# A change to a kernel

A Trainium2 kernel in raw Bass. Each change is traced through the code before it is run; then its result is given, and at the end why.

## The inputs

From the reference program:

~~~python
kernel_name = 'mk_early_fusion_d2_tok_img1024_r4_2afa81'
~~~

The reference program's inputs, by name, type and shape:

~~~text
x: float32 [8, 256, 256, 1]
txt: float32 [8, 32, 256]
L0_tok_Wa: float32 [1024, 1]
L0_tok_ba: float32 [1]
L0_tok_Wd1: float32 [3072, 3]
L0_tok_bd1: float32 [3]
L0_tok_Wd2: float32 [12288, 3]
L0_tok_bd2: float32 [3]
L0_tok_Wd3: float32 [49152, 3]
L0_tok_bd3: float32 [3]
L0_attn_Wq: float32 [256, 256]
L0_attn_bq: float32 [256]
L0_attn_Wk: float32 [256, 256]
L0_attn_bk: float32 [256]
L0_attn_Wv: float32 [256, 256]
L0_attn_bv: float32 [256]
L0_ffn_router_weight: float32 [8, 256]
L0_ffn_correction_bias: float32 [8]
L0_ffn_w_gate: float32 [8, 256, 128]
L0_ffn_w_up: float32 [8, 256, 128]
L0_ffn_w_down: float32 [8, 128, 256]
L0_ffn_sw_gate: float32 [256, 128]
L0_ffn_sw_up: float32 [256, 128]
L0_ffn_sw_down: float32 [128, 256]
L1_attn_Wq: float32 [256, 256]
L1_attn_bq: float32 [256]
L1_attn_Wk: float32 [64, 256]
L1_attn_bk: float32 [64]
L1_attn_Wv: float32 [64, 256]
L1_attn_bv: float32 [64]
L1_attn_Wo: float32 [256, 256]
L1_attn_bo: float32 [256]
L1_ffn_gate_w: float32 [8, 256]
L1_ffn_lb_bias: float32 [8]
L1_ffn_expert_gate_w: float32 [8, 128, 256]
L1_ffn_expert_up_w: float32 [8, 128, 256]
L1_ffn_expert_down_w: float32 [8, 256, 128]
L1_ffn_shared_gate_w: float32 [256, 256]
L1_ffn_shared_up_w: float32 [256, 256]
L1_ffn_shared_down_w: float32 [256, 256]
~~~

## The kernel

This version passes the check below. Parts that the changes do not touch are left out, as marked.

~~~python
from contextlib import ExitStack
import concourse.bass as bass
from concourse import mybir
ALU = mybir.AluOpType
ACT = mybir.ActivationFunctionType
# ... lines 6 to 11 stand in the diff
RG = P // IMGS
SIDE = 256
D = 256
KC = D // P
ROWS = SIDE // RG
TXT_T = 2
NT = ROWS + TXT_T
TOK = NT * P
POS = TOK // IMGS
GT = 3
NG = NT // GT
GW = GT * P
REST = NT - GT
NPW = 6
NE = 8
LN_EPS = 1e-5
# ... lines 28 to 44 left out
WCOLS = {0: (9 * KC * P, 9 * KC * P, 9 * D), 1: (10 * KC * P, 10 * KC * P, 10 * D)}
def wait(eng, sem, value):
    if isinstance(value, int) and value <= 0:
        return
    eng.wait_ge(sem, value)
class Own:
# ... lines 51 to 55 left out
    def settle(self):
        self.eng.wait_ge(self.sem, self.base + self.n)
    def loop(self, lo, hi, per, body):
        start = self.base + self.n
        with self.eng.Fori(lo, hi) as i:
            self.base, self.n = start + (i - lo) * per, 0
            body(i)
            assert self.n == per, (self.n, per)
        self.base, self.n = start + (hi - lo) * per, 0
def build(nc, A, out):
# ... lines 66 to 75 left out
    def keep(name, shape, dt=F32):
        size = 4
        for n in shape[1:]:
            size *= n
        t = at(name, shape, dt, top[0])
        top[0] += (size + 31) // 32 * 32
        return t
    h = keep("h", [P, NT, D])
    xTh = keep("xTh", [P, KC, TOK], F32R)
    xTl = keep("xTl", [P, KC, TOK], F32R)
    ident = keep("ident", [P, P])
    same_img = keep("same_img", [P, P])
    far_mask = keep("far_mask", [P, P])
    spread = keep("spread", [P, 2, P])
    halves = keep("halves", [P, 2])
    ones = keep("ones", [P, P])
    stats = keep("stats", [P, NT, 6])
# ... lines 93 to 98 stand in the diff
    bq1 = keep("bq1", [P, 3])
    bo1 = keep("bo1", [P, D])
    cb0 = keep("cb0", [P, NE])
    lb1 = keep("lb1", [P, NE])
    rw = [keep(f"rw{x}", [P, KC, NE]) for x in range(2)]
    rwh = [keep(f"rwh{x}", [P, KC, NE], F32R) for x in range(2)]
    rwl = [keep(f"rwl{x}", [P, KC, NE], F32R) for x in range(2)]
    cmb = keep("cmb", [P, NT, 10])
    R1 = top[0]
    o = [R1]
    def seq(name, shape, dt=F32, cur=o):
        size = 4
        for n in shape[1:]:
            size *= n
        t = at(name, shape, dt, cur[0])
        cur[0] += (size + 31) // 32 * 32
        return t
# ... lines 116 to 127 left out
    o[0] = max(o[0], R1 + 2 * 3 * 10 * D * 4 + 4 * sum(WCOLS[0]))
# ... lines 129 to 131 left out
    lg = seq("lg", [P, 10])
# ... lines 133 to 139 left out
    wb = [base0 + NT * D * 4]
    qkv_raw = seq("qkv_raw", [P, 3, KC, D], cur=wb)
    qkv_h = seq("qkv_h", [P, 3, KC, D], F32R, cur=wb)
    qkv_l = seq("qkv_l", [P, 3, KC, D], F32R, cur=wb)
    assert wb[0] <= base0 + NT * D * 4 + 2 * KC * TOK * 4
    FW = 3 * 10 * D * 4
    wk = [R1 + 3 * FW]
    xwh = seq("xwh", [P, KC, GW], F32R, cur=wk)
    xwl = seq("xwl", [P, KC, GW], F32R, cur=wk)
    xn = seq("xn", [P, GT, D], cur=wk)
    qT = seq("qT", [P, KC, GW], cur=wk)
    km2 = seq("km2", [P, KC, GW], cur=wk)
    qsq = seq("qsq", [P, KC, GW], cur=wk)
    ksq = seq("ksq", [P, KC, GW], cur=wk)
    qs = seq("qs", [P, GW], cur=wk)
    ks = seq("ks", [P, GW], cur=wk)
    v_sb = seq("v_sb", [P, GT, D], cur=wk)
# ... lines 157 to 164 left out
    assert wd0_at <= R1 + 2 * FW and R1 + 2 * FW + 4 * sum(WCOLS[0]) <= wd0_end
    for L in range(2):
        n = sum(WCOLS[L])
# ... lines 168 to 171 left out
    def w_part(t, L, part):
        ne = 9 + L
        a = sum(WCOLS[L][:part])
        v = t[:, a:a + WCOLS[L][part]]
        return v.rearrange("p (e k i) -> p e k i", e=ne, k=KC) if part < 2 else v.rearrange("p (e d) -> p e d", e=ne)
    fk = [R1 + 3 * FW]
    xnc = seq("xnc", [P, 2, GT, D], cur=fk)
# ... lines 179 to 182 left out
    t2 = seq("t2", [P, NT, NE], cur=fk)
    t3 = seq("t3", [P, NT, NE], cur=fk)
    tot = seq("tot", [P, 2 * NE], cur=fk)
    hk = [fk[0]]
    sg = seq("sg", [P, 2, GW], cur=hk)
# ... lines 188 to 193 stand in the diff
    PR = seq("PR", [P, (NRA + NRB) * 3, CW], cur=k1)
    VA = [seq(f"VA{p}", [P, NKT, NGQ, 32], cur=k1) for p in range(2)]
    qf = [seq(f"qf{p}", [P, 3, POS], cur=k1) for p in range(2)]
    qh = seq("qh", [P, 3, POS], F32R, cur=k1)
    ql = seq("ql", [P, 3, POS], F32R, cur=k1)
# ... lines 199 to 201 left out
    xn1 = at("xn1", [P, 2, GT, D], F32, k1[0])
# ... lines 203 to 209 left out
    ak = [max(k1[0], o[0], wk[0], hk[0])]
    recb = at("recb", [P, NGQ, POS], F32, ak[0])
    a1raw = seq("a1raw", [P, KC, 3 * P], cur=ak)
    lgT = seq("lgT", [NE, 2, GW], cur=ak)
    assert ak[0] - 4 * NGQ * POS >= max(k1[0], o[0], wk[0], hk[0])
    xnp = at("xnp", [P, 2, GT, D], F32, ak[0])
    a1h = seq("a1h", [P, KC, 3 * P], F32R, cur=ak)
    a1l = seq("a1l", [P, KC, 3 * P], F32R, cur=ak)
    wo = seq("wo", [P, NGQ // 2, D], cur=ak)
    assert 6 * D * 4 <= 2 * KC * 3 * P * 4
    PS = ctx.enter_context(nc.psum_tensor("PS", [P, 8, 512], F32))
# ... lines 221 to 225 left out
    S = {}
    def sem(name):
        if name not in S:
            S[name] = ctx.enter_context(nc.semaphore(name))
        return S[name]
    names = """d_x0 d_x1 t_det t_T t_ev t_acc d_txt d_const d_masks d_wd d_wD d_bias d_qkv d_small d_w0 d_w10 d_w11 d_a1 d_wo d_out
        dve_own act_own pool_own var_ready std_ready
        dots_ready dots_sum wex_in wex_ready wts_ready dsc_ready img_done
# ... lines 234 to 240 stand in the diff
    for n in names:
        sem(n)
    for c in "cep":
# ... lines 244 to 250 stand in the diff
    block = ctx.enter_context(nc.Block())
    def group_ps(bank):
        return PS[:, bank:bank + 2, :].rearrange("p b (t c) -> p (b t) c", t=2)[:, 0:GT, :]
    def img(t, i):
        return t.rearrange("p (j c) -> p j c", j=NT)[:, :, ds(i * RG, RG)]
# ... lines 256 to 278 left out
    def _(sp):
        for n in range(2):
            sp.dma_start(x_in[:, n * 8:n * 8 + 8, :], A["x"][:, n * 8:n * 8 + 8, :]).then_inc(s[f"d_x{n}"], 16)
        for n, t in enumerate((ident, same_img, far_mask)):
# ... lines 283 to 291 left out
        sp.dma_start(bv0[:, :], A["bv0"].broadcast_to([P, D])).then_inc(s["d_small"], 16)
        sp.dma_start(bq1[:, :], A["bq1"]).then_inc(s["d_small"], 16)
        sp.dma_start(bo1[:, :], A["bo1"].broadcast_to([P, D])).then_inc(s["d_small"], 16)
        sp.dma_start(cb0[:, :], A["cb0"].broadcast_to([P, NE])).then_inc(s["d_small"], 16)
        sp.dma_start(lb1[:, :], A["lb1"].broadcast_to([P, NE])).then_inc(s["d_small"], 16)
        for L in range(2):
# ... lines 298 to 321 left out
        sp.wait_ge(s["e_const"], 2)
# ... lines 323 to 344 left out
        half = sum(WCOLS[1]) // 2
        for n in range(2):
            sp.dma_start(W_raw[1][:, n * half:(n + 1) * half], A["w1"][:, n * half:(n + 1) * half]).then_inc(s[f"d_w1{n}"], 16)
        with sp.Fori(0, NG) as g:
            sp.wait_ge(s["f1_acc"], 10 * (g + 1))
            sp.dma_start(out[:, ds(g * GT, GT), :], h[:, ds(g * GT, GT), :]).then_inc(s["d_out"], 16)
        sp.wait_ge(s["d_out"], 16 * NG)
    @block.gpsimd
    def _(pool):
        own = Own(pool, s["pool_own"])
        nc.gpsimd.memset(ones[:, :], 1.0).then_inc(s["const_pool"], 1)
        nc.gpsimd.memset(unit[:, :], 1.0).then_inc(s["const_pool"], 1)
        nc.gpsimd.memset(cmb[:, :, :], 1.0).then_inc(s["const_pool"], 1)
        pool.wait_ge(s["const_pool"], 3)
        pool.wait_ge(s["qkv_hi"], 1)
        nc.gpsimd.tensor_tensor(qkv_l[:, :, :, :], qkv_raw[:, :, :, :], qkv_h[:, :, :, :].bitcast(F32), ALU.subtract).then_inc(s["qkv_split"], 1)
        pool.wait_ge(s["d_small"], 16 * 8)
        pool.wait_ge(s["qkv_hi"], 2)
        for L in range(2):
            nc.gpsimd.tensor_tensor(rwl[L][:, :, :], rw[L][:, :, :], rwh[L][:, :, :].bitcast(F32), ALU.subtract).then_inc(s["rw_split0"], 1)
        n0 = sum(WCOLS[0]) // NG
        def l0(i):
            pool.wait_ge(s["b_aqk"], 2 * i + 1)
            wait(pool, s["b_d2"], i)
            nc.gpsimd.tensor_tensor(qs[:, :], qsq[:, 0], qsq[:, 1], ALU.add)
            pool.wait_ge(s["b_aqk"], 2 * i + 2)
            nc.gpsimd.tensor_tensor(ks[:, :], ksq[:, 0], ksq[:, 1], ALU.add).then_inc(s["b_qs"], 1)
            pool.wait_ge(s["b_xn"], i + 1)
            for t in range(GT):
                nc.gpsimd.tensor_tensor(h[:, ds(i * GT + t, 1), :].squeeze(1), h[:, ds(i * GT + t, 1), :].squeeze(1), bv0[:, :], ALU.add).then_inc(s["b_hb"], 1)
            pool.wait_ge(s["w_hi0"], i + 1)
            nc.gpsimd.tensor_tensor(W_l[0][:, ds(i * n0, n0)], W_raw[0][:, ds(i * n0, n0)], W_h[0][:, ds(i * n0, n0)].bitcast(F32), ALU.subtract).then_inc(s["w_split0"], 1)
        l0(0)
        with pool.Fori(1, NG) as i:
            l0(i)
        pool.wait_ge(s["e_a1h"], 1)
        nc.gpsimd.tensor_tensor(a1l[:, :, :], a1raw[:, :, :], a1h[:, :, :].bitcast(F32), ALU.subtract).then_inc(s["e_a1"], 1)
        pool.wait_ge(s["f0_acc"], NG * 9)
        nc.gpsimd.memset(neg1[:, :], -1.0).then_inc(s["e_const"], 1)
        nc.gpsimd.memset(MX[:, :, :], 0.0).then_inc(s["e_const"], 1)
        def low_halves(i):
            for m in range(3):
# ... lines 387 to 389 left out
                nc.gpsimd.tensor_tensor(ql[:, m], qf[i % 2][:, m], qh[:, m].bitcast(F32), ALU.subtract).then_inc(s["e_split"], 1)
# ... lines 391 to 396 left out
            own(nc.gpsimd.memset(VA[p][0:KT, :, 1::2, 0:1], 1.0))
        own(nc.gpsimd.memset(recb[:, :, :], 0.0))
        own.settle()
        pool.sem_inc(s["e_const"], 1)
        low_halves(1)
# ... lines 402 to 408 stand in the diff
            pool.wait_ge(s["e_y"], i + 1)
            for q in range(NGQ // 2):
                nc.gpsimd.tensor_tensor(img(yT[:, q, :], i), recb[:, 2 * q, :].rearrange("p (j c) -> p j c", j=NT),
                                        recb[:, 2 * q + 1, :].rearrange("p (j c) -> p j c", j=NT), ALU.add).then_inc(s["e_yt"], 1)
        for it in range(1, IMGS + 3):
# ... lines 414 to 417 left out
            if 3 <= it < 6:
                for j in range((it - 3) * NG, (it - 2) * NG):
                    nc.gpsimd.tensor_tensor(h[:, j, :], h[:, j, :], bo1[:, :], ALU.add).then_inc(s["e_bo"], 1)
        pool.wait_ge(s["e_yl"], (NGQ + 2) * NLATE)
        n1 = sum(WCOLS[1]) // NG
        for g in range(NPW):
            z = slice(g * n1, g * n1 + n1)
            pool.wait_ge(s["w_hi1"], g + 1)
            nc.gpsimd.tensor_tensor(W_l[1][:, z], W_raw[1][:, z], W_h[1][:, z].bitcast(F32), ALU.subtract).then_inc(s["w_split1"], 1)
    @block.scalar
    def _(act):
        A_ = nc.scalar.activation
        for j in range(NCK // 4):
            act.wait_ge(s["t_T"], j + 1)
            A_(detT[:, j * 4 * P:(j + 1) * 4 * P], PS[:, j, :], ACT.Copy).then_inc(s["t_ev"], 1)
        act.wait_ge(s["d_qkv"], 16)
        A_(qkv_h[:, :, :, :], qkv_raw[:, :, :, :], ACT.Copy).then_inc(s["qkv_hi"], 1)
        act.wait_ge(s["d_small"], 16 * 8)
        A_(rwh[0][:, :, :], rw[0][:, :, :], ACT.Copy)
        A_(rwh[1][:, :, :], rw[1][:, :, :], ACT.Copy).then_inc(s["qkv_hi"], 1)
        act.wait_ge(s["wex_in"], 1)
        A_(wex[:, 0:9], wex[:, 0:9], ACT.Exp)
        A_(wex[:, 9:10], lg[:, 9:10], ACT.Exp, scale=-1.0).then_inc(s["wex_ready"], 1)
        act.wait_ge(s["wts_ready"], 1)
        for n in (2, 1, 0):
            c = 3 * (2 - n) + 2
            A_(dsc[n][:, :, :], det[n][:, 2], ACT.Copy, scale=wts[:, c:c + 1]).then_inc(s["dsc_ready"], 1)
        roots = [0]
        def std(a, n):
            roots[0] += 1
            act.wait_ge(s["var_ready"], roots[0])
            A_(rstd[:, a:a + n], mt[:, 0, a:a + n], ACT.Sqrt).then_inc(s["std_ready"], 1)
        std(0, GT)
        n0 = sum(WCOLS[0]) // NG
        def ln_hi(i):
            act.wait_ge(s["b_T"], i + 1)
            wait(act, s["b_v"], i)
            A_(xwh[:, :, :].rearrange("p k (t c) -> p t k c", t=GT), group_ps(2).rearrange("p t (k c) -> p t k c", k=KC), ACT.Copy).then_inc(s["b_hi"], 1)
        def l0(i, prev, cur, nxt):
            if cur:
                wait(act, s["b_qs"], i)
                act.wait_ge(s["b_dqk"], 2 * i + 1)
                A_(qsq[:, :, :], qT[:, :, :], ACT.Square).then_inc(s["b_aqk"], 1)
            if prev:
                act.wait_ge(s["b_pt"], i)
                wait(act, s["b_av"], i - 1)
                A_(PT[:, :, :], PS[:, 7, 0:GW].rearrange("p (t c) -> p t c", t=GT), ACT.Copy).then_inc(s["b_ptev"], 1)
            if cur:
                act.wait_ge(s["b_dqk"], 2 * i + 2)
                A_(ksq[:, :, :], km2[:, :, :], ACT.Square, scale=0.5).then_inc(s["b_aqk"], 1)
                act.wait_ge(s["b_v"], i + 1)
                wait(act, s["b_av"], i)
                A_(v_sb[:, :, :], group_ps(4), ACT.Copy).then_inc(s["b_vev"], 1)
            if nxt:
                ln_hi(i + 1)
            if cur:
                if isinstance(i, int) and i == 0:
                    act.wait_ge(s["d_w0"], 16)
                A_(W_h[0][:, ds(i * n0, n0)], W_raw[0][:, ds(i * n0, n0)], ACT.Copy).then_inc(s["w_hi0"], 1)
# ... lines 477 to 479 left out
                for t in range(GT):
                    ins = A_(Pm[:, t], dm[:, t], ACT.Exp, bias=hb[:, t:t + 1], scale=-0.5, accum_out=rs[:, t:t + 1])
                ins.then_inc(s["b_exp"], 1)
        ln_hi(0)
        std(GT, REST)
        l0(0, False, True, True)
        with act.Fori(1, NG - 1) as i:
# ... lines 487 to 489 left out
        std(0, REST)
        def high(c, g, bank):
            act.wait_ge(s[f"{c}_T"], g + 1)
            A_(xTh[:, :, ds(g * GW, GW)].rearrange("p k (t c) -> p t k c", t=GT), group_ps(bank).rearrange("p t (k c) -> p t k c", k=KC), ACT.Copy).then_inc(s[f"{c}_hi"], 1)
        def logits(L, g, b, bank):
            act.wait_ge(s[f"f{L}_lg"], g + 1)
            A_(lgT[:, b], PS[0:NE, bank, 0:GW], ACT.Copy).then_inc(s[f"f{L}_lgT"], 1)
        def prep(c, off, L=None):
            for g in range(NG):
                high(c, g, g % 2 * 2 + off)
                if g == 1:
                    std(REST, GT)
                if L is not None and g:
                    logits(L, g - 1, (g - 1) % 2, 6)
            if L is not None:
                logits(L, NG - 1, 1, 6)
        def sigmoid(L, bank):
            if L == 0:
                act.wait_ge(s["f0_lgt"], NG)
                A_(sc[:, :, :], PS[:, bank, 0:NT * NE].rearrange("p (j e) -> p j e", e=NE), ACT.Sigmoid).then_inc(s["f0_sig"], 1)
# ... lines 510 to 518 stand in the diff
                    act.wait_ge(s[f"f{L}_gu"], n + 1)
                    A_(sg[:, b], PS[:, b, 0:GW], ACT.Silu).then_inc(s[f"f{L}_silu"], 1)
# ... lines 521 to 528 stand in the diff
        A_(a1h[:, :, :], a1raw[:, :, :], ACT.Copy).then_inc(s["e_a1h"], 1)
# ... lines 530 to 537 stand in the diff
        def high_part(i, m):
            act.wait_ge(s["e_prev"], 3 * i + m + 1)
            if m == 0:
                wait(act, s["e_oh"], 16 * i)
                wait(act, s["e_split"], 3 * i)
            A_(qh[:, m], qf[i % 2][:, m], ACT.Copy).then_inc(s["e_hi3"], 1)
        def turn(it):
            for U in range(NU):
# ... lines 546 to 548 left out
                if U - 1 == VT_U and live(it, 1):
                    i = it - 1
                    if i == 0:
                        act.wait_ge(s["e_const"], 3)
                    act.wait_ge(s["e_vt"], i + 1)
                    wait(act, s["e_avt"], (i - 1) * NAV)
                    for kt in range(NKT):
                        ins = A_(VA[i % 2][0:KT, kt, :, :].rearrange("p (a x) (b d) -> p a (x b) d", x=2, b=2)[:, :, 0:4:3, :],
                                 PS[0:KT, 7, kt * P + 64:kt * P + P].rearrange("p (a b d) -> p a b d", a=2, b=2), ACT.Copy)
                    ins.then_inc(s["e_va"], 1)
                if live(it, 2):
# ... lines 560 to 567 left out
                    A_(PR[0:KT, ca:cb + 1:cb - ca, :], PS[0:KT, b:b + 2, 0:CW], ACT.Exp).then_inc(s["e_exp"], 1)
# ... lines 569 to 593 left out
        def y_raw(i, n):
            act.wait_ge(s["e_avt"], NAV * i + NKT * (n + 1))
            wait(act, s["e_y"], i - 2)
            A_(yr[i % 3][:, Y_G[n]], PS[:, 6, 0:POS], ACT.Copy).then_inc(s["e_yr"], 1)
# ... lines 598 to 605 left out
        n1 = sum(WCOLS[1]) // NG
        A_(unit[:, :], unit[:, :], ACT.Sqrt)
        for c in range(NG):
# ... lines 609 to 611 left out
            A_(W_h[1][:, z], W_raw[1][:, z], ACT.Copy).then_inc(s["w_hi1"], 1)
        std(0, NT)
# ... lines 614 to 619 left out
        experts(1, 3)
    @block.vector
    def _(dve):
        V = nc.vector
        own = Own(dve, s["dve_own"])
        roots = [0]
        def moments(a, n):
            z = slice(a, a + n)
            me, mo = stats[:, z, 1], stats[:, z, 4]
            own(V.tensor_tensor(mt[:, 0, z], me, mo, ALU.add))
            own(V.tensor_tensor(mt[:, 1, z], me, mo, ALU.subtract))
            own(V.tensor_tensor(mt[:, 2, z], stats[:, z, 2], stats[:, z, 5], ALU.add))
            own.settle()
            own(V.tensor_scalar(mv[:, z, 0], mt[:, 0, z], 0.5, None, ALU.mult))
            own(V.scalar_tensor_tensor(out=mt[:, 3, z], in0=mt[:, 1, z], scalar=0.25, in1=mt[:, 1, z], op0=ALU.mult, op1=ALU.mult))
            own.settle()
            own(V.scalar_tensor_tensor(out=mv[:, z, 1], in0=mt[:, 2, z], scalar=1.0 / D, in1=mt[:, 3, z], op0=ALU.mult, op1=ALU.add))
            own.settle()
            V.tensor_scalar(mt[:, 0, z], mv[:, z, 1], LN_EPS, None, ALU.add).then_inc(s["var_ready"], 1)
# ... lines 639 to 644 left out
        for n in range(NLV):
# ... lines 646 to 655 left out
            V.tensor_tensor(det[n][:, 0], lv[:, :, 0, :], lv[:, :, 1, :], ALU.subtract).then_inc(s["t_det"], 1)
            V.tensor_tensor(det[n][:, 1], hv[:, :, 0, :], hv[:, :, 1, :], ALU.add).then_inc(s["t_det"], 1)
            V.tensor_tensor(det[n][:, 2], hv[:, :, 0, :], hv[:, :, 1, :], ALU.subtract).then_inc(s["t_det"], 1)
            if n == NLV - 1:
                V.tensor_tensor(app[n], lv[:, :, 0, :], lv[:, :, 1, :], ALU.add).then_inc(s["t_det"], 1)
# ... lines 661 to 677 left out
        V.tensor_reduce(lg[:, :], dmul[:, :, :], AX_X, ALU.add).then_inc(s["dots_ready"], 1)
# ... lines 679 to 687 left out
        V.tensor_tensor(e3, l3, wmx[:, :].unsqueeze(2).broadcast_to([P, 3, 3]), ALU.subtract).then_inc(s["wex_in"], 1)
# ... lines 689 to 699 left out
        V.tensor_scalar(app[2], app[2], wts[:, 9:10], None, ALU.mult).then_inc(s["wts_ready"], 1)
        dve.wait_ge(s["wts_ready"], 1)
        for n in (2, 1, 0):
# ... lines 703 to 712 left out
            dst = app[n - 1][:, :, :] if n else h[:, 0:ROWS, :]
# ... lines 714 to 719 left out
        def bn(j, tile):
            return V.bn_stats(stats[:, ds(j, 1), :].squeeze(1), tile)
# ... lines 722 to 733 left out
        def ln_lo(i):
            dve.wait_ge(s["b_hi"], i + 1)
            V.tensor_tensor(xwl[:, :, :].rearrange("p k (t c) -> p t k c", t=GT), group_ps(2).rearrange("p t (k c) -> p t k c", k=KC),
                            xwh[:, :, :].rearrange("p k (t c) -> p t k c", t=GT).bitcast(F32), ALU.subtract).then_inc(s["b_x"], 1)
        def l0(i, prev, cur, nxt):
# ... lines 739 to 770 left out
            if cur:
# ... lines 772 to 778 left out
                V.tensor_scalar(hb[:, :], mn[:, :], 0.5, None, ALU.mult).then_inc(s["b_dm"], 1)
# ... lines 780 to 795 left out
        moments(0, REST)
# ... lines 797 to 800 left out
        def low(c, g, bank):
            dve.wait_ge(s[f"{c}_hi"], g + 1)
            V.tensor_tensor(xTl[:, :, ds(g * GW, GW)].rearrange("p k (t c) -> p t k c", t=GT), group_ps(bank).rearrange("p t (k c) -> p t k c", k=KC),
                            xTh[:, :, ds(g * GW, GW)].rearrange("p k (t c) -> p t k c", t=GT).bitcast(F32), ALU.subtract).then_inc(s[f"{c}_lo"], 1)
        def prep(c, buf, off):
            for g in range(NG):
                low(c, g, g % 2 * 2 + off)
                if g + 2 == NG - 1:
                    invert(REST, GT)
                if g + 2 < NG:
                    xn_(c, g + 2, buf[:, g % 2])
        def bias_logits():
            dve.wait_ge(s["f1_lgt"], NG)
            V.tensor_tensor(sc[:, :, :], PS[:, 7, 0:NT * NE].rearrange("p (j e) -> p j e", e=NE),
                            lb1[:, :].unsqueeze(1).broadcast_to([P, NT, NE]), ALU.add).then_inc(s["f1_lraw"], 1)
        def compare(L):
            if L == 0:
                dve.wait_ge(s["f0_sig"], 1)
                own(V.tensor_tensor(sv[:, :, :], sc[:, :, :], cb0[:, :].unsqueeze(1).broadcast_to([P, NT, NE]), ALU.add))
# ... lines 820 to 833 left out
                own(V.tensor_tensor(t1[:, :, 4:6], t3[:, :, 0:2], t3[:, :, 6:8], ALU.add))
# ... lines 835 to 838 left out
                own(V.tensor_tensor(sv[:, :, :].rearrange("p j (g q) -> p j g q", g=2), sv[:, :, :].rearrange("p j (g q) -> p j g q", g=2),
                                    t2[:, :, 4:6].unsqueeze(3).broadcast_to([P, NT, 2, 4]), ALU.mult))
# ... lines 841 to 850 left out
        def weigh(L):
            own(V.tensor_reduce(t1[:, :, :], ra[:, :, :, :], AX_X, ALU.add))
# ... lines 853 to 855 left out
            own(V.tensor_tensor(t3[:, :, :], t2[:, :, :], sc[:, :, :], ALU.mult))
            own.settle()
            own(V.tensor_reduce(t1[:, :, 0:1].squeeze(2), t3[:, :, :], AX_X, ALU.add))
            own.settle()
            own(V.tensor_scalar(t1[:, :, 1:2].squeeze(2), t1[:, :, 0:1].squeeze(2), (1e-20, 1e-8)[L], None, ALU.add))
            own.settle()
            own(V.reciprocal(t1[:, :, 2:3].squeeze(2), t1[:, :, 1:2].squeeze(2)))
            own.settle()
            rcp = t1[:, :, 2:3].broadcast_to([P, NT, NE])
            if L == 0:
                own(V.tensor_tensor(cmb[:, :, 0:NE], t3[:, :, :], rcp, ALU.mult))
                own.settle()
                return
            own(V.tensor_tensor(sv[:, :, :], t3[:, :, :], rcp, ALU.mult))
            own.settle()
            own(V.tensor_reduce(tot[:, 0:NE], t2[:, :, :].rearrange("p j e -> p e j"), AX_X, ALU.add))
            own(V.tensor_reduce(tot[:, NE:2 * NE], sv[:, :, :].rearrange("p j e -> p e j"), AX_X, ALU.add))
            own.settle()
            dve.sem_inc(s["f1_tot"], 1)
        def average():
# ... lines 876 to 880 left out
            own(V.tensor_tensor(t1[:, 2, :], PS[:, 7, NE:2 * NE], t1[:, 1, :], ALU.mult))
            own.settle()
            own(V.tensor_tensor(cmb[:, :, 0:NE], t2[:, :, :], t1[:, 2:3, :].broadcast_to([P, NT, NE]), ALU.mult))
            own.settle()
        def experts(L, gu, before_last=None):
            ne = 9 + L
            per = gu * ne
            def gated(n, k):
                b = k % 2
                dve.wait_ge(s[f"f{L}_silu"], n + 1)
                wait(dve, s[f"f{L}_ah"], n - 1)
                V.tensor_tensor(aa[:, b], sg[:, b], PS[:, 2 + b, 0:GW], ALU.mult).then_inc(s[f"f{L}_mul"], 1)
            def low(n, k):
                b = k % 2
# ... lines 895 to 903 stand in the diff
                wait(dve, s[f"f{L}_acc"], n)
                for t in range(GT):
                    hj = h[:, ds(g * GT + t, 1), :].squeeze(1)
                    ins = V.scalar_tensor_tensor(out=hj, in0=PS[:, b + t // 2, (t % 2) * D:(t % 2) * D + D],
                                                 scalar=cmb[:, ds(g * GT + t, 1), e:e + 1].squeeze(1), in1=hj, op0=ALU.mult, op1=ALU.add)
                ins.then_inc(s[f"f{L}_acc"], 1)
            def body(r, first=False):
                for k in range(per):
                    n = r * per + k
                    if first and k == 0:
                        compare(L)
                    gated(n, k)
                    if first and k == 1 and L == 1:
                        average()
                    low(n, k)
# ... lines 919 to 932 stand in the diff
            dve.wait_ge(s[f"f{L}_acc"], NG * ne)
        def ahead(c, buf):
            invert(0, REST)
            xn_(c, 0, buf[:, 0])
            xn_(c, 1, buf[:, 1])
        ahead("c", xnc)
        l0(NG, True, False, False)
# ... lines 940 to 955 stand in the diff
            if m == 2:
                wait(dve, s["e_vt"], i - 1)
            V.tensor_scalar(qf[i % 2][:, m], PS[:, project_bank(i, m), 0:POS], bq1[:, m:m + 1], (0.25, 0.25, 1.0)[m], ALU.add, ALU.mult).then_inc(s["e_prev"], 1)
        def turn(it):
            for U in range(NU):
                k, c = s_at(U)
                if live(it, k):
                    i, hf = it - k, c // (NSH // 2)
                    dve.wait_ge(s["e_s"], NSH * i + c + 1)
                    if i == 0 and c == 0:
                        dve.wait_ge(s["e_const"], 2)
# ... lines 967 to 972 left out
                for i, b in maxima_at(it, U):
# ... lines 974 to 977 left out
                    V.tensor_tensor(Ml[:, b], PS[0:NSH, 7, 0:P], Mh[:, b].bitcast(F32), ALU.subtract).then_inc(s["e_msplit"], 1)
# ... lines 979 to 983 left out
                for c in late_at(it, U):
# ... lines 985 to 993 left out
                    V.scalar_tensor_tensor(out=b, in0=yr[i % 3][:, g], scalar=halves[:, g % 2:g % 2 + 1], in1=b, op0=ALU.mult, op1=ALU.mult)\
                        .then_inc(s["e_yl"], 1)
                    if g % 2:
                        a = (qf[0][:, 0], qf[0][:, 2])[g // 2]
                        dve.wait_ge(s["e_yl"], late_done(c) - 1)
                        V.tensor_tensor(img(yT[:, g // 2, :], i), a.rearrange("p (j c) -> p j c", j=NT), b.rearrange("p (j c) -> p j c", j=NT), ALU.add)\
# ... lines 1000 to 1004 left out
        dve.wait_ge(s["e_bo"], NT)
        dve.wait_ge(s["e_pr"], 3 * IMGS)
        def residual(g):
            z = slice(g * GT, g * GT + GT)
            dve.wait_ge(s["g_wo"], g + 1)
            V.tensor_tensor(h[:, z, :], group_ps(2 * (g % 3)), h[:, z, :], ALU.add).then_inc(s["g_res"], 1)
            dve.wait_ge(s["g_res"], g + 1)
            for t in range(GT):
                own(bn(g * GT + t, h[:, g * GT + t, :]))
        def low_weights(c):
            z = slice(c * n1, c * n1 + n1)
            dve.wait_ge(s["w_hi1"], c + 1)
            V.tensor_tensor(W_l[1][:, z], W_raw[1][:, z], W_h[1][:, z].bitcast(F32), ALU.subtract).then_inc(s["w_split1"], 1)
# ... lines 1018 to 1023 left out
        moments(0, NT)
        n1 = sum(WCOLS[1]) // NG
# ... lines 1026 to 1035 left out
        experts(1, 3)
    @block.tensor
    def _(pe):
# ... lines 1039 to 1046 left out
        def warm_up(n):
            for _ in range(n):
                M(PS[:, 6, 0:GW].rearrange("p (t c) -> p t c", t=GT), ones[:, :], same_img[:, :].unsqueeze(1).broadcast_to([P, GT, P]), start=True, stop=True)
        def det_transposes(j):
# ... lines 1051 to 1053 left out
            for c in range(4 * j, 4 * j + 4):
                at_ = flat[0][:, c * P:c * P + P] if c < n0 else flat[1][:, (c - n0) * P:(c - n0) * P + P] if c < n0 + n1 \
# ... lines 1056 to 1058 left out
        def det_dots(j):
            pe.wait_ge(s["t_ev"], j + 1)
            n0, n1 = (sizes[0] - ND) // P, sizes[1] // P
            for c in range(4 * j, 4 * j + 4):
                a, first, last = (96, 0, n0 - 1) if c < n0 else (48, n0, n0 + n1 - 1) if c < n0 + n1 else (0, n0 + n1, n0 + n1 + 1)
# ... lines 1064 to 1075 left out
        M(PS[:, 7, 0:10], same_img[:, :], lg[:, :], start=True, stop=True).then_inc(s["dots_sum"], 1)
        def transposes(i):
            pe.wait_ge(s["b_xn"], i + 1)
            wait(pe, s["b_dqk"], 2 * i)
            for t in range(GT):
                for k in range(KC):
                    c = (t % 2) * D + k * P
                    ins = nc.tensor.transpose(PS[:, 2 + t // 2, c:c + P], xn[:, t, k * P:k * P + P], ident[:, :])
            ins.then_inc(s["b_T"], 1)
        def l0(i, prev, cur, nxt):
            if cur:
                pe.wait_ge(s["b_x"], i + 1)
                wait(pe, s["b_res"], i - 1)
                for m in range(4):
                    c = (m % 2) * P
                    ins = split3(PS[:, m, 0:GW], [(qkv_h[:, m // 2, k, c:c + P], qkv_l[:, m // 2, k, c:c + P], xwh[:, k], xwl[:, k]) for k in range(KC)])
                ins.then_inc(s["b_qk"], 1)
            if prev:
                pe.wait_ge(s["b_exp"], i)
                for t in range(GT):
                    ins = nc.tensor.transpose(PS[:, 7, t * P:t * P + P], Pm[:, t], ident[:, :])
                ins.then_inc(s["b_pt"], 1)
            if cur:
                wait(pe, s["b_vev"], i)
                for t in range(GT):
                    ins = split3(PS[:, 4 + t // 2, (t % 2) * D:(t % 2) * D + D],
                                 [(xwh[:, k, t * P:t * P + P], xwl[:, k, t * P:t * P + P], qkv_h[:, 2, k], qkv_l[:, 2, k]) for k in range(KC)])
                ins.then_inc(s["b_v"], 1)
            if prev:
# ... lines 1105 to 1108 left out
                for t in range(GT):
                    ins = M(PS[:, t // 2, (t % 2) * D:(t % 2) * D + D], PT[:, t], v_sb[:, t], start=True, stop=True)
# ... lines 1111 to 1131 left out
        with pe.Fori(2, NG - 1) as i:
# ... lines 1133 to 1135 left out
        def transpose_group(c, g, buf, bank):
            pe.wait_ge(s[f"{c}_xn"], g + 1)
            for t in range(GT):
                for k in range(KC):
                    at_ = (t % 2) * D + k * P
                    ins = nc.tensor.transpose(PS[:, bank + t // 2, at_:at_ + P], buf[:, t, k * P:k * P + P], ident[:, :])
            ins.then_inc(s[f"{c}_T"], 1)
        def router(L, c, g, bank):
# ... lines 1144 to 1146 left out
            split3(PS[0:NE, bank, 0:GW], [(rwh[L][:, k], rwl[L][:, k], xTh[:, k, ds(g * GW, GW)], xTl[:, k, ds(g * GW, GW)]) for k in range(KC)])\
                .then_inc(s[f"f{L}_lg"], 1)
        def router_back(L, g, b, bank):
            pe.wait_ge(s[f"f{L}_lgT"], g + 1)
            for t in range(GT):
                c = (g * GT + t) * NE
                ins = nc.tensor.transpose(PS[:, bank, c:c + NE], lgT[:, b, t * P:t * P + P], ident[0:NE, 0:NE])
            ins.then_inc(s[f"f{L}_lgt"], 1)
        def prep(c, buf, off, L):
            for g in range(NG):
                if g > 1:
                    pe.wait_ge(s[f"{c}_lo"], g - 1)
                transpose_group(c, g, buf[:, g % 2], g % 2 * 2 + off)
                if g:
                    router(L, c, g - 1, 6)
                if g > 1:
                    router_back(L, g - 2, g % 2, 7)
            router(L, c, NG - 1, 6)
            router_back(L, NG - 2, 0, 7)
            router_back(L, NG - 1, 1, 7)
# ... lines 1167 to 1182 stand in the diff
            Gh, Gl = w_part(W_h[L], L, 0), w_part(W_l[L], L, 0)
            Uh, Ul = w_part(W_h[L], L, 1), w_part(W_l[L], L, 1)
            Dh, Dl = w_part(W_h[L], L, 2), w_part(W_l[L], L, 2)
            def gate_up(n, g, e, k):
                b = k % 2
                wait(pe, s[f"f{L}_mul"], n - 1)
                xs = [(xTh[:, c, ds(g * GW, GW)], xTl[:, c, ds(g * GW, GW)]) for c in range(KC)]
                split3(PS[:, b, 0:GW], [(Gh[:, e, c], Gl[:, e, c], *xs[c]) for c in range(KC)])
                split3(PS[:, 2 + b, 0:GW], [(Uh[:, e, c], Ul[:, e, c], *xs[c]) for c in range(KC)]).then_inc(s[f"f{L}_gu"], 1)
            def down(n, e, k):
                b = k % 2
                pe.wait_ge(s[f"f{L}_al"], n + 1)
                wait(pe, s[f"f{L}_acc"], n - 1)
                for t in range(GT):
                    c = slice(t * P, t * P + P)
                    ins = split3(PS[:, 4 + 2 * b + t // 2, (t % 2) * D:(t % 2) * D + D], [(ah[:, b, c], al[:, b, c], Dh[:, e], Dl[:, e])])
                ins.then_inc(s[f"f{L}_dn"], 1)
            def body(r, first=False):
                for k in range(per):
                    n = r * per + k
                    gate_up(n, r * gu + k // ne, k % ne, k)
# ... lines 1204 to 1209 stand in the diff
            with pe.Fori(1, NG // gu) as r:
                body(r)
            down(NG * ne - 1, ne - 1, per - 1)
        pe.wait_ge(s["rw_split0"], 2)
# ... lines 1214 to 1220 stand in the diff
                wait(pe, s[last[0][0]], last[0][1])
        def project(i, m):
            bank = project_bank(i, m)
            if i > 1:
                wait_misc()
                last[0] = ("e_prev", 3 * i + m + 1)
            split3(PS[:, bank, 0:POS].rearrange("p (j c) -> p j c", j=NT),
                   [(a1h[:, k, m * P:m * P + P], a1l[:, k, m * P:m * P + P], img(xTh[:, k, :], i), img(xTl[:, k, :], i)) for k in range(KC)]).then_inc(s["e_pr"], 1)
# ... lines 1229 to 1242 left out
        def values(i, n, kt):
# ... lines 1244 to 1246 left out
            if n == 0 and kt == 0:
                pe.wait_ge(s["e_va"], i + 1)
                pe.wait_ge(s["e_const"], 4)
# ... lines 1250 to 1257 left out
        def keep_busy(n, bank=6):
            for _ in range(n):
                M(PS[:, bank, 0:GW], xTh[:, 0, 0:P], xTh[:, 1, 0:GW], start=True, stop=True)
        def turn(it):
            for U in range(NU):
# ... lines 1263 to 1291 left out
                if U == VT_U and live(it, 1):
                    pe.wait_ge(s["e_prev"], 3 * it)
                    wait_misc()
                    for kt in range(NKT):
                        ins = nc.tensor.transpose(PS[0:KT, 7, kt * P:kt * P + P], qf[(it - 1) % 2][:, 2, kt * KT:kt * KT + KT], ident[:, :])
# ... lines 1297 to 1306 left out
                for i, b in maxima_at(it, U):
                    pe.wait_ge(s["e_mx"], NSH * i + NSH // 2 * (b + 1))
                    wait_misc()
                    nc.tensor.transpose(PS[:, 7, 0:P], MX[:, b], ident[:, :]).then_inc(s["e_mT"], 1)
                    last[0] = ("e_msplit", 2 * i + b + 1)
                if it >= IMGS - 1:
                    if late_busy(it, U):
# ... lines 1314 to 1321 stand in the diff
        warm_up(WARM)
        last[0] = ("e_prev", 6)
        for it in range(1, IMGS + 3):
            turn(it)
        warm_up(6)
        pe.wait_ge(s["e_yt"], NGQ // 2 * (IMGS - NLATE))
        pe.wait_ge(s["e_yl"], (NGQ + 2) * NLATE)
        def out_project(g):
            wait(pe, s["g_res"], g - 2)
            for t in range(GT):
                j = g * GT + t
                b = 2 * (g % 3) + t // 2
                for q in range(NGQ // 2):
                    ins = M(PS[:, b, (t % 2) * D:(t % 2) * D + D], yT[:, q, j * P:j * P + P], wo[:, q, :], start=(q == 0), stop=(q == NGQ // 2 - 1))
# ... lines 1336 to 1354 left out
        pe.wait_ge(s["w_split1"], NG)
        experts(1, 3)
    ctx.close()
PR_U = [7, 12, 16]
VT_U = 8
# ... lines 1360 to 1366 stand in the diff
WARM = 10
Y_G = [0, 2, 1, 3]
AV_U = [9, 10, 11, 13, 14, 15, 18, 19, 20, 22, 23, 24]
def s_at(U):
    c = S_LEAD + U
# ... lines 1372 to 1409 left out
def kernel(x, txt, L0_tok_Wa, L0_tok_ba, L0_tok_Wd1, L0_tok_bd1, L0_tok_Wd2, L0_tok_bd2, L0_tok_Wd3, L0_tok_bd3,
# ... lines 1411 to 1422 left out
    arr["txt"] = f(txt).reshape(IMGS, TXT_T, RG, D).transpose(0, 2, 1, 3).reshape(P, TXT_T, D)
# ... lines 1424 to 1446 left out
    def rows_in(w):
        return w.reshape(KC, P, w.shape[-1]).transpose(1, 0, 2)
# ... lines 1449 to 1456 left out
    def ffn(gate, up, down):
        ge = lambda w: w.reshape(w.shape[0], KC, P, P).transpose(2, 0, 1, 3).reshape(P, -1)
# ... lines 1459 to 1462 left out
    two = lambda w: w.reshape(2, P, D)
    arr["w1"] = ffn(np.concatenate([f(L1_ffn_expert_gate_w), two(f(L1_ffn_shared_gate_w))]).transpose(0, 2, 1),
                    np.concatenate([f(L1_ffn_expert_up_w), two(f(L1_ffn_shared_up_w))]).transpose(0, 2, 1),
                    np.concatenate([f(L1_ffn_expert_down_w), f(L1_ffn_shared_down_w).reshape(D, 2, P).transpose(1, 0, 2)]).transpose(0, 2, 1))
# ... lines 1467 to 1470 left out
    ins, A = {}, {}
# ... lines 1472 to 1482 left out
~~~

## The check

Each version is built for the chip and then run in the instruction-level simulator with its race detector on. The run must end, and the outputs must be finite and agree with the reference within bounds. A version can fail by a data race, a semaphore race, a deadlock, NaN or inf, wrong values, a read of memory that it has not written, or a refusal by the build. The simulator fills memory that was never written with NaN and refuses most reads of bytes that still belong to an earlier tile.

## Change 1, to the kernel above

~~~diff
--- before.py
+++ after.py
@@ -6,6 +6,7 @@
 AX_X = mybir.AxisListType.X
 F32 = mybir.dt.float32
 F32R = mybir.dt.float32r
+I32 = mybir.dt.int32
 ds = bass.ds
 P = 128
 IMGS = 8
@@ -93,6 +94,10 @@
     mv = keep("mv", [P, NT, 2])
     mt = keep("mt", [P, 4, NT])
     rstd = keep("rstd", [P, NT])
+    gst = keep("gst", [P, GT, 6])
+    gm = keep("gm", [P, 6, GT])
+    gbits = keep("gbits", [P, 1, GT], I32)
+    grs = keep("grs", [P, GT])
     unit = keep("unit", [P, 1])
     bqk0 = keep("bqk0", [P, 4])
     bv0 = keep("bv0", [P, D])
@@ -188,6 +193,7 @@
     aa = seq("aa", [P, 2, GW], cur=hk)
     ah = seq("ah", [P, 2, GW], F32R, cur=hk)
     al = seq("al", [P, 2, GW], F32R, cur=hk)
+    xT = seq("xT", [P, GT, KC, P], cur=hk)
     k1 = [R1]
     QS = [seq(f"QS{p}", [P, NGQ // 2 * HQ], F32R, cur=k1) for p in range(NQB)]
     KS = [seq(f"KS{p}", [P, NGQ // 2 * POS], F32R, cur=k1) for p in range(NQB)]
@@ -234,7 +240,7 @@
         const_pool qkv_hi qkv_split rw_split0 rw_split1
         b_xn b_T b_hi b_x b_qk b_dqk b_aqk b_qs b_hb b_v b_vev b_d2 b_dm b_exp b_pt b_ptev b_av b_res
         w_hi0 w_split0 w_hi1 w_split1
-        e_const e_a1h e_a1 e_bo
+        e_const e_a1h e_a1 e_bo e_xt e_tt e_xc e_th e_tl
         e_pr e_prev e_split e_oh e_ol e_q0 e_in0 e_in1 e_in2 e_in3 e_vt e_va e_s e_mx e_mT e_msplit e_mout e_min0 e_min1
         e_st e_exp e_avt e_yr e_so e_sums e_ro e_rb e_rec e_y e_yt e_sb e_yl e_hi3
         g_wo g_res""".split()
@@ -244,7 +250,7 @@
         for n in ("xn", "T", "hi", "lo"):
             sem(f"{c}_{n}")
     for L in range(2):
-        for n in ("lg", "lgT", "lgt", "st", "sig", "lraw", "tot", "sum", "cmb", "gu", "silu", "mul", "ah", "al", "dn", "acc"):
+        for n in ("lg", "lgT", "lgt", "sig", "lraw", "tot", "sum", "cmb", "gu", "silu", "mul", "ah", "al", "dn", "acc"):
             sem(f"f{L}_{n}")
     assert len(S) < 200, len(S)
     s = S
@@ -402,7 +408,8 @@
         pool.wait_ge(s["e_split"], 6)
         nc.gpsimd.memset(PR[KT:P, :, :], 0.0).then_inc(s["e_const"], 1)
         pool.wait_ge(s["e_const"], 4)
-        pool.wait_ge(s["e_xn"], NG)
+        pool.wait_ge(s["e_xt"], GT * (NG - 1))
+        pool.wait_ge(s["e_xn"], 1)
         def divide(i):
             pool.wait_ge(s["e_rb"], 16 * 2 * HPG * (i + 1))
             nc.gpsimd.tensor_tensor(recb[:, :, :], yr[i % 3][:, :, :], recb[:, :, :], ALU.mult).then_inc(s["e_y"], 1)
@@ -510,9 +517,13 @@
             else:
                 act.wait_ge(s["f1_lraw"], 1)
                 A_(sc[:, :, :], sc[:, :, :], ACT.Sigmoid).then_inc(s["f1_sig"], 1)
+        def tile_high(g, t):
+            j = g * GT + t
+            act.wait_ge(s["e_xc"], j + 1)
+            A_(xTh[:, :, ds(j * P, P)], xT[:, t], ACT.Copy).then_inc(s["e_th"], 1)
         def experts(L, gu):
             ne = 9 + L
-            def body(r):
+            def body(r, first=False):
                 for k in range(gu * ne):
                     n = r * (gu * ne) + k
                     b = k % 2
@@ -521,8 +532,11 @@
                     act.wait_ge(s[f"f{L}_mul"], n + 1)
                     wait(act, s[f"f{L}_dn"], n - 1)
                     A_(ah[:, b], aa[:, b], ACT.Copy).then_inc(s[f"f{L}_ah"], 1)
+                    q = (k - 1) % ne
+                    if L == 0 and not (first and k <= ne) and HIGH_Q <= q < HIGH_Q + GT:
+                        tile_high(r * gu + (k - 1) // ne - 1, q - HIGH_Q)
             turns = NG // gu
-            body(0)
+            body(0, True)
             with act.Fori(1, turns) as r:
                 body(r)
         act.wait_ge(s["d_a1"], 16)
@@ -530,8 +544,8 @@
         prep("c", 2, 0)
         sigmoid(0, 7)
         experts(0, 2)
-        std(0, REST)
-        prep("e", 0)
+        act.wait_ge(s["e_T"], 1)
+        A_(xTh[:, :, REST * P:].rearrange("p k (t c) -> p t k c", t=GT), group_ps(0).rearrange("p t (k c) -> p t k c", k=KC), ACT.Copy).then_inc(s["e_hi"], 1)
         def ring_free(G, ring, a):
             if G >= ring:
                 act.wait_ge(s["e_avt"], values_done(G - ring, a))
@@ -895,9 +909,6 @@
                 dve.wait_ge(s[f"f{L}_ah"], n + 1)
                 wait(dve, s[f"f{L}_dn"], n - 1)
                 V.tensor_tensor(al[:, b], aa[:, b], ah[:, b].bitcast(F32), ALU.subtract).then_inc(s[f"f{L}_al"], 1)
-            def tile_stats(n, g, t):
-                dve.wait_ge(s["f0_acc"], n + 1 - t)
-                bn(g * GT + t, h[:, ds(g * GT + t, 1), :].squeeze(1)).then_inc(s["f0_st"], 1)
             def accumulate(n, g, e, k):
                 b = 4 + 2 * (k % 2)
                 dve.wait_ge(s[f"f{L}_dn"], n + 1)
@@ -919,14 +930,21 @@
                     if first and k == 0:
                         weigh(L)
                     g = r * gu + (k - 1) // ne
+                    q = (k - 1) % ne
+                    ahead_of = L == 0 and not (first and k <= ne)
+                    if ahead_of and q:
+                        next_rows(g - 1, q, (k - 1) % per % 2)
                     if not first or k >= 1:
-                        accumulate(n - 1, g, (k - 1) % ne, (k - 1) % per)
-                    if L == 0 and (k - 1) % ne < GT and (not first or k >= 1 + ne):
-                        tile_stats(n - 2, g - 1, (k - 1) % ne)
+                        accumulate(n - 1, g, q, (k - 1) % per)
+                    if ahead_of and not q:
+                        next_rows(g - 1, 0, None)
             assert per % 2 == 0
             body(0, True)
-            with dve.Fori(1, NG // gu) as r:
-                body(r)
+            if L == 0:
+                own.loop(1, NG // gu, ROW_OPS * gu, body)
+            else:
+                with dve.Fori(1, NG // gu) as r:
+                    body(r)
             if before_last is not None:
                 before_last()
             accumulate(NG * ne - 1, NG - 1, ne - 1, per - 1)
@@ -940,16 +958,78 @@
         own.settle()
         moments(REST, GT)
         prep("c", xnc, 2)
-        def before_last():
-            dve.wait_ge(s["f0_st"], REST)
-            moments(0, REST)
-            ahead("e", xn1)
-        experts(0, 2, before_last)
+        def tile_bn(g, t):
+            own(V.bn_stats(gst[:, t], h[:, ds(g * GT + t, 1), :].squeeze(1)))
+        def row_sums():
+            own(V.tensor_tensor(gm[:, 0], gst[:, :, 1], gst[:, :, 4], ALU.add))
+            own(V.tensor_tensor(gm[:, 1], gst[:, :, 1], gst[:, :, 4], ALU.subtract))
+            own(V.tensor_tensor(gm[:, 2], gst[:, :, 2], gst[:, :, 5], ALU.add))
+        def row_roots():
+            own.settle()
+            own(V.tensor_scalar(gm[:, 3], gm[:, 0], 0.5, None, ALU.mult))
+            own(V.scalar_tensor_tensor(out=gm[:, 4], in0=gm[:, 1], scalar=0.25, in1=gm[:, 1], op0=ALU.mult, op1=ALU.mult))
+            own.settle()
+            own(V.scalar_tensor_tensor(out=gm[:, 5], in0=gm[:, 2], scalar=1.0 / D, in1=gm[:, 4], op0=ALU.mult, op1=ALU.add))
+            own.settle()
+            own(V.tensor_scalar(gm[:, 0], gm[:, 5], LN_EPS, None, ALU.add))
+            own.settle()
+            own(V.tensor_scalar(gbits[:, 0], gm[:, 0].bitcast(I32), 1, None, ALU.logical_shift_right))
+            own.settle()
+            own(V.tensor_scalar(grs[:, :].bitcast(I32), gbits[:, 0], -1, 0x5f3759df, ALU.mult, ALU.add))
+            own.settle()
+        def newton():
+            own(V.scalar_tensor_tensor(out=gm[:, 1], in0=grs[:, :], scalar=-0.5, in1=grs[:, :], op0=ALU.mult, op1=ALU.mult))
+            own.settle()
+            own(V.tensor_tensor(gm[:, 2], gm[:, 1], gm[:, 0], ALU.mult))
+            own.settle()
+            own(V.scalar_tensor_tensor(out=grs[:, :], in0=gm[:, 2], scalar=1.5, in1=grs[:, :], op0=ALU.add, op1=ALU.mult))
+            own.settle()
+        def tile_rows(g, t):
+            return V.tensor_scalar(xnc[:, 0, t], h[:, ds(g * GT + t, 1), :].squeeze(1), gm[:, 3, t:t + 1], grs[:, t:t + 1], ALU.subtract, ALU.mult)
+        def tile_copy(g, t, b):
+            dve.wait_ge(s["e_tt"], g * GT + t + 1)
+            V.tensor_copy(xT[:, t], PS[:, 5 + 2 * b, D:2 * D].rearrange("p (k c) -> p k c", k=KC)).then_inc(s["e_xc"], 1)
+        def tile_low(g, t):
+            j = g * GT + t
+            dve.wait_ge(s["e_th"], j + 1)
+            V.tensor_tensor(xTl[:, :, ds(j * P, P)], xT[:, t], xTh[:, :, ds(j * P, P)].bitcast(F32), ALU.subtract).then_inc(s["e_tl"], 1)
+        def next_rows(g, q, b):
+            if q == 0:
+                tile_bn(g, 0)
+                tile_bn(g, 1)
+            if q == 1:
+                tile_bn(g, 2)
+                own.settle()
+                row_sums()
+            if q == 2:
+                row_roots()
+            if q == 3:
+                newton()
+                newton()
+            if q == 4:
+                newton()
+            if q in (4, 5, 6):
+                tile_rows(g, q - 4).then_inc(s["e_xt"], 1)
+            if q in (5, 6, 7):
+                tile_copy(g, q - 5, b)
+            if q in (7, 8):
+                tile_low(g, q - 7)
+            if q == 8:
+                tile_low(g, 2)
+        experts(0, 2, lambda: next_rows(NG - 2, 8, 1))
         for t in range(GT):
-            own(bn(REST + t, h[:, REST + t, :]))
+            tile_bn(NG - 1, t)
         own.settle()
-        moments(REST, GT)
-        prep("e", xn1, 0)
+        row_sums()
+        row_roots()
+        for _ in range(3):
+            newton()
+        for t in range(GT):
+            ins = tile_rows(NG - 1, t)
+        ins.then_inc(s["e_xn"], 1)
+        dve.wait_ge(s["e_hi"], 1)
+        V.tensor_tensor(xTl[:, :, REST * P:].rearrange("p k (t c) -> p t k c", t=GT), group_ps(0).rearrange("p t (k c) -> p t k c", k=KC),
+                        xTh[:, :, REST * P:].rearrange("p k (t c) -> p t k c", t=GT).bitcast(F32), ALU.subtract).then_inc(s["e_lo"], 1)
         def query_rows(i, m):
             dve.wait_ge(s["e_pr"], 3 * i + m + 1)
             wait(dve, s["e_split"], 3 * (i - 1))
@@ -1167,16 +1247,23 @@
         def keep_warm(n):
             for _ in range(n):
                 M(PS[:, 4, 0:GW], a1h[:, 0, 0:P], a1h[:, 1, :], start=True, stop=True)
-        def rows_for_images():
+        def last_rows():
             pe.wait_ge(s["e_a1h"], 1)
             pe.wait_ge(s["f0_acc"], NG * 9 - 1)
-            keep_warm(12)
-            for g in range(NG):
-                if g > 1:
-                    pe.wait_ge(s["e_lo"], g - 1)
-                transpose_group("e", g, xn1[:, g % 2], g % 2 * 2)
-                if g:
-                    keep_warm(WARM_E[g - 1])
+            keep_warm(WARM_E[0])
+            pe.wait_ge(s["e_xn"], 1)
+            for t in range(GT):
+                for k in range(KC):
+                    at_ = (t % 2) * D + k * P
+                    ins = nc.tensor.transpose(PS[:, t // 2, at_:at_ + P], xnc[:, 0, t, k * P:k * P + P], ident[:, :])
+            ins.then_inc(s["e_T"], 1)
+            keep_warm(WARM_E[1])
+        def tile_transposes(g, t, n, b):
+            wait(pe, s["f0_acc"], n - 1)
+            pe.wait_ge(s["e_xt"], g * GT + t + 1)
+            for k in range(KC):
+                ins = nc.tensor.transpose(PS[:, 5 + 2 * b, D + k * P:D + k * P + P], xnc[:, 0, t, k * P:k * P + P], ident[:, :])
+            ins.then_inc(s["e_tt"], 1)
         def experts(L, gu):
             ne = 9 + L
             per = gu * ne
@@ -1204,6 +1291,9 @@
                     if L == 1 and first and k == 2:
                         pe.wait_ge(s["f1_tot"], 1)
                         M(PS[:, 7, 0:2 * NE], ones[:, :], tot[:, :], start=True, stop=True).then_inc(s["f1_sum"], 1)
+                    q = (k - 1) % ne
+                    if L == 0 and not (first and k <= ne) and q in (5, 6, 7):
+                        tile_transposes(r * gu + (k - 1) // ne - 1, q - 5, n - 1, (k - 1) % 2)
                     if not first or k >= 1:
                         down(n - 1, (k - 1) % ne, (k - 1) % per)
             body(0, True)
@@ -1214,7 +1304,7 @@
         prep("c", xnc, 2, 0)
         pe.wait_ge(s["w_split0"], NG)
         experts(0, 2)
-        rows_for_images()
+        last_rows()
         last = [None]
         def wait_misc():
             if last[0] is not None:
@@ -1314,8 +1404,9 @@
                         wait_misc()
                     keep_busy(late_busy(it, U), 7)
         pe.wait_ge(s["e_a1"], 1)
-        pe.wait_ge(s["e_lo"], NG)
-        pe.wait_ge(s["e_hi"], NG)
+        pe.wait_ge(s["e_tl"], GT * (NG - 1))
+        pe.wait_ge(s["e_lo"], 1)
+        pe.wait_ge(s["e_hi"], 1)
         for m in range(6):
             project(m // 3, m % 3)
         pe.wait_ge(s["e_prev"], 6)
@@ -1360,7 +1451,9 @@
 MT_U = [11, 3]
 SUM_U, SM_U, REC_U, RO_U, RB_U = [9, 10], 14, 16, 17, list(range(4, 12))
 WARM_P = 12
-WARM_E = [22, 5, 5, 5, 9]
+WARM_E = [28, 9]
+HIGH_Q = 6
+ROW_OPS = 21
 S_LEAD = -2
 NLATE = 2
 LATE = [(0, 4), (0, 7), (0, 10), (0, 13), (0, 16), (1, 0), (1, 4), (1, 8)]
~~~

### Trace

1. The diff in order.
   - Adds I32 and keeps gst, gm, gbits, grs.
   - Places xT [P,3,2,128], 3072 bytes, after al.
   - Adds semaphores e_xt, e_tt, e_xc, e_th, e_tl and drops f{L}_st.
   - Pool: the wait `e_xn` NG becomes `e_xt` 15 and `e_xn` 1.
   - ACT: adds tile_high (xT to xTh) inside experts at HIGH_Q, and one last copy from banks 0 and 1; removes std(0, REST) and prep("e").
   - DVE: removes tile_stats; adds next_rows, own.loop with ROW_OPS, and a tail for the last group through xnc, gm and grs.
   - PE: replaces rows_for_images with last_rows; adds tile_transposes into bank 5+2b, columns 256:512; changes the waits before project.
   - Constants: WARM_E, HIGH_Q = 6, ROW_OPS = 21.

2. Sizes. RG = 16, ROWS = 16, NT = 18, NG = 6, REST = 15. For L = 0: ne = 9, gu = 2, per = 18. The loops run r = 0 (first), then r = 1 and 2, so n runs 0..53.

3. Does own.loop's assert hold? Per group, q=0 gives 2 own operations. q=1 gives 1 + 3. `row_roots` gives 6 (gm3, gm4, gm5, gm0, gbits, grs). q=3 gives 6 and q=4 gives 3. The sum is 21. A looped body holds q=0..4 for two groups, so n = 42 = `ROW_OPS * gu`. compare and weigh run only when first. The assert holds.

4. DVE trips. In body(0), k=10..17 gives q=0..7 of group 0. In body(1), k=0 gives (−1)%9 = 8, g = 2 − 1 = 1, hence next_rows(0, 8). k=1..9 is group 1, and k=10..17 is group 2, q=0..7. body(2) covers group 2 q=8, group 3 q=0..8 and group 4 q=0..7. The remaining call is `lambda: next_rows(NG - 2, 8, 1)`, which is group 4 q=8. DVE's coverage is complete, with 15 tile_low calls.

5. Does the first bn read settled h? At q=0, next_rows comes after accumulate, whose `wait(dve, s[f"f{L}_acc"], n)` has n equal to the outer n−1. It therefore covers every earlier accumulate, the finished group's last included. The bn of t=2 at q=1 is later still. After experts, `dve.wait_ge(s[f"f{L}_acc"], NG * ne)` covers the tail.

6. Arithmetic. `gm[:, 0].bitcast(I32)` is shifted right by 1, and then −1·v + 0x5f3759df is computed in fp32. The Trainium skill says the Vector engine is exact only below 2^24, so the seed is off by tens of units in the last place at 1e9. That is far below the seed's own few percent error. Three Newton steps bring that to fp32 level. Each step has a settle between write and read. Values are fine.

7. Buffer reuse of xnc and xT. tile_rows of the next group rewrites xnc[:,0,t] at q=4..6, after tile_copy of the previous group waited `e_tt`, so PE has finished reading. xT[:,t] is rewritten at q=5..7, after the previous group's tile_low waited `e_th`, so ACT has read it. Both close. For the last group, the Pool memset of MX follows f0_acc 54, and MX's placement is in lines left out, so overlap with xnc cannot be settled.

8. PE trips. `q in (5, 6, 7)` occurs at k=15, 16, 17 of body(0), at k=6, 7, 8 and 15, 16, 17 of body(1), and the same in body(2). That makes 3 + 6 + 6 = 15 transposes of tiles, groups 0..4. `wait(pe, s["f0_acc"], n - 1)` with the outer n−1 passed in asks n−2, which retires the turn of equal bank parity. DVE's b = (k−1)%18%2 equals PE's (k−1)%2. e_tt reaches 15.

9. Bank sharing. After tile_transposes PE enters down(n−1), whose t=2 writes bank 5+2b, columns 0:256. DVE's tile_copy reads columns 256:512 of that bank. down waits for `f0_al` of turn n−1, reached in DVE's previous turn, and not for e_xc. Does a line order the two? None printed does. The bytes are disjoint, and the transposed data survives since `start` clears only bits. The Trainium skill does say that two engines on one bank and quadrant at once collide even at disjoint columns. This stays a possible fault, dependent on timing: tile_copy is 256 elements, and down does the matmuls of t=0 and t=1 in the other bank first.

10. ACT trips. The condition is `not (first and k <= ne) and HIGH_Q <= q < HIGH_Q + GT`, so q is in {6, 7, 8}.
   - body(0): k=16 gives tile_high(0,0) and k=17 gives tile_high(0,1). That is 2.
   - body(1): k=0 has q=8 and group 2 − 1 − 1 = 0, tile_high(0,2). k=7, 8, 9 give group 1. k=16, 17 give group 2, t=0 and 1. That is 6.
   - body(2): k=0 gives (2,2). k=7, 8, 9 give group 3. k=16, 17 give (4,0) and (4,1). That is 6.
   The total is 14.

11. Is tile_high(4,2) issued anywhere else? It would need q=8 at k=0 of body(3), but `turns = NG // gu` = 3 ends the loop at r=2. DVE has an explicit call for q=8 of group 4. ACT has none: `experts(0, 2)` is followed directly by `act.wait_ge(s["e_T"], 1)`. The hunks print the end of ACT's experts and the lines after its call in full.

12. Who waits for the fifteenth? next_rows(4, 8, 1) calls tile_low(4, 1), which waits e_th ≥ 14 and passes. It then calls tile_low(4, 2) with j = 14, `dve.wait_ge(s["e_th"], j + 1)` = 15. Only tile_high increments e_th, and it stops at 14.

13. Chain. DVE stops before accumulate(53) and never writes the last rows, so e_xn stays 0. PE passes f0_acc ≥ 53, runs keep_warm and stops at `pe.wait_ge(s["e_xn"], 1)`. ACT stops at e_T ≥ 1, which PE gives only after that. Pool stops at f0_acc ≥ 54. No engine can move.

14. Is there an earlier ACT block? tile_high(g,0) at q=6 follows ah of turn n and waits e_xc, which DVE gives at q=5 of the preceding turn. DVE's tile_low(g,0) at q=7 needs tile_high from q=6, and tile_low(g,2) at q=8 needs ACT's same-turn q=8 copy, issued after ah(n). Those meet in the middle trips, so the run reaches the tail.

15. Root counts. ACT loses std(0, REST) and std(REST, GT); DVE loses the two matching moments calls. var_ready stays balanced.

16. Weighing. The missing fifteenth e_th increment stops the run on every schedule. The bank 5+2b sharing is only possible and would report earlier if it counts. The forecast is a hang of DVE at e_th ≥ 15, with ACT, PE and Pool behind it.

Verdict before the run: it deadlocks (chance of passing: 3 in 100).

### Result

The version failed with a data race.

~~~text
PsumBankConflict: PSUM bank conflict (core 0): DVE READ(PS) and the earlier PE WRITE(PS) both use PSUM bank 5, partitions 0-31, and nothing orders them: the earlier instruction is PE instruction #860 and engine DVE is only synchronized with PE instructions through #851.
Prior Instruction I-6033 :  PE Matmult out=[dt.float32@PS_set+2560:[[4096, 128], [1, 256]]] in=[dt.float32r@W0l_127_set+5888:[[6912, 128], [1, 256]], dt.float32r@ah_142_set+256:[[768, 128], [1, 128]]] start_tensor_calc=False stop_tensor_calc=True tile_size=(128, 128) tile_position=(0, 0)  update:S[f0_dn]++1
Current Instruction I-2864 : DVE TensorCopy wait:S[e_tt]>=1 out=[dt.float32@xT_144_set:[[768, 128], [1, 256]]] in=[dt.float32@PS_set+2816:[[4096, 128], [1, 256]]]  update:S[e_xc]++1
~~~

## Trying a fix

Step 9 named it: PE's down matmul #860 writes bank 5 while DVE's tile_copy, synchronized only through #851, reads it. The copy must await that turn's f0_dn, leaving f0_acc to guard reuse. Steps 11 and 12 found the other fault: ACT owes tile_high(NG - 2, GT - 1).

~~~diff
--- before.py
+++ after.py
@@ -545,4 +545,5 @@
         sigmoid(0, 7)
         experts(0, 2)
+        tile_high(NG - 2, GT - 1)
         act.wait_ge(s["e_T"], 1)
         A_(xTh[:, :, REST * P:].rearrange("p k (t c) -> p t k c", t=GT), group_ps(0).rearrange("p t (k c) -> p t k c", k=KC), ACT.Copy).then_inc(s["e_hi"], 1)
@@ -989,4 +990,5 @@
         def tile_copy(g, t, b):
             dve.wait_ge(s["e_tt"], g * GT + t + 1)
+            dve.wait_ge(s["f0_dn"], (g + 1) * 9 + t + 6)
             V.tensor_copy(xT[:, t], PS[:, 5 + 2 * b, D:2 * D].rearrange("p (k c) -> p k c", k=KC)).then_inc(s["e_xc"], 1)
         def tile_low(g, t):
~~~

Tile t is copied at q = t + 5, when down has index 9(g + 1) + t + 5, so the new count covers it. That down needs only earlier DVE turns, and accumulate waits for the same count next, so no cycle appears. The copy precedes that accumulate, which guards the bank's next write. e_th now reaches 15. What remains is the unprinted placement of MX and VA against xnc, which the last rows now use late. Chance of passing: 77 in 100.

The patched version failed with a data race.

~~~text
RaceCondition: Single-core race (core 0)
WRITE(xnc_132) without proper synchronization with prior op WRITE(MX_158) which is Pool instruction #50, but this WRITE is only synchronized with Pool instructions through #47.
Prior Instruction I-583 :  PL Memset out=[dt.float32@MX_158_set:[[256, 128], [1, 256]]] mode=Const constant=0  update:S[e_const]++1
Current Instruction I-3860 : DVE TensorScalarPtr wait:S[dve_own]>=316 out=[dt.float32@xnc_132_set:[[1536, 128], [1, 256]]] in=[dt.float32@h_49_set+3840:[[4608, 128], [1, 256]], dt.float32@gm_63_set+9:[[18, 128], [1, 1]], dt.float32@grs_65_set:[[3, 128], [1, 1]]] op0=AluOpType.subtract reverse0=False op1=AluOpType.mult reverse1=False apply_transpose=False is_tensor_scalar_addr=False is_scalar_tensor_tensor=False is_tensor_tensor_scan=False negate_second_output=False 
~~~

### A second try, on top of the first

The bank conflict on bank 5 is gone; the run now reaches the tail, where a fault hidden by the first shows. DVE's `tile_rows` for the last group writes `xnc` from h at offset 3840 = 15 * D, tile REST. Pool instruction #50, the memset of `MX`, shares those bytes, and DVE is synchronized with Pool only through #47. Pool sets `MX` after `f0_acc` 54, which DVE's last accumulate gives before its tail. The change moved these last rows from `xn1` to `xnc`, so `f0_acc` no longer ends the use of `xnc`. A repair can hold Pool until PE has read the rows: `e_T` comes with the last transpose, which follows `e_xn`. Waiting before neg1 and `MX` also holds back the later Pool memsets; a wait at the DVE write would not stop `MX` from being overwritten.

~~~diff
--- before.py
+++ after.py
@@ -387,4 +387,5 @@
         nc.gpsimd.tensor_tensor(a1l[:, :, :], a1raw[:, :, :], a1h[:, :, :].bitcast(F32), ALU.subtract).then_inc(s["e_a1"], 1)
         pool.wait_ge(s["f0_acc"], NG * 9)
+        pool.wait_ge(s["e_T"], 1)
         nc.gpsimd.memset(neg1[:, :], -1.0).then_inc(s["e_const"], 1)
         nc.gpsimd.memset(MX[:, :, :], 0.0).then_inc(s["e_const"], 1)
~~~

`e_T` orders Pool after PE's reads of `xnc` and, through `e_xn`, after DVE's writes. PE needs only `e_a1h`, `f0_acc` 53 and `e_xn` to give it, and none of these waits for the delayed memsets; `e_a1` is issued by Pool earlier. So no cycle is seen. The risk is an unprinted writer, likely a DMA by SP, that also reaches the bytes of `xnc` or `xT` before the tail ends. Chance of passing: 85 in 100.

The patched version passed the check.

The run passed; the patched version was not run on a chip. It cures the three faults. `f0_dn` and `tile_high` came in one try, so no run tested either alone. The `e_T` wait holds back the `MX` memset, `neg1` and all Pool work behind them until PE's last transposes are done, so it gives up their overlap with DVE's tail up to `e_xn` and with those transposes. Another place to mend is the last group's buffer: `xn1`, used before the change, would leave Pool's wait alone.

## Why change 1 failed

The rule for the first fault is in the message and in the Trainium skill's PSUM page: ordering is owed per bank and quadrant, and disjoint columns still collide. Before the change DVE read the banks that `down` fills only in `accumulate`, after `f0_dn`, and `f0_acc` guarded their reuse. `tile_copy` kept the second guard, since it comes before that turn's `accumulate` in DVE's order, but lacked the first: `e_tt` ends with the transposes, and `down` follows them on the same queue.

The fault between `MX` and `xnc` was one of lifetime. Two buffers on the same bytes need the last use of one ordered before the first write of the other. `f0_acc` served for `xnc` while its last readers were the transposes of `prep("c")`, before the experts. Once the tail fills it again, that count says nothing of it.

A chip could be harmed by the bank sharing: by that page, overlapping accesses raise `PSUM_COLLISION` and the reader mostly gets wrong data. Whether the two would overlap in time was not run.

The trace in hindsight. Step 9 found the pair and the missing order, then discounted it as "a possible fault, dependent on timing". Step 16 repeated that and ranked the hang first. The check asks for an ordering, not an overlap, so the conflict was as certain as the hang. It also comes first: k=15 of `body(0)`, while the missing `e_th` increment matters only after the looped trips.

The hang in steps 10 to 13 follows from the printed code, but the failing run stopped before it, so it was never seen. The first try added the missing `tile_high`, and the next run reached the last group's rows.

Step 7 named the third fault, `MX` against `xnc`, and rightly left it open, since the placement of `MX` is not printed. The second run settled it. Step 16 then dropped it from the weighing. The patched version has none of the three.

To carry over. When new data is parked in the unused half of a PSUM bank, check every TensorE write to that bank in the quadrants read, not only the write of the reader's own columns: each must either be covered by the reader's wait or be held until the read is done. An unordered pair in an early trip is reported ahead of a hang at the loop's end. When a buffer gets a later use, check again each wait that lets another buffer take its bytes.
